# A change to a kernel

A Trainium2 kernel in raw Bass. Each change is traced through the code before it is run; then its result is given, and at the end why.

## The inputs

The reference program's inputs, by name, type and shape:

~~~text
x: float32 [32, 128, 128]
cond_512: float32 [32, 64]
itok_BxS_0_999: int32 [32, 128]
itok_BxS_0_4: int32 [32, 128]
cond_64: float32 [32, 64]
fside_Bx32_0: float32 [32, 32]
mask_BxS_ik0: int32 [32, 128]
L0_cond_k_aff_w: float32 [128, 64]
L0_cond_k_aff_b: float32 [128]
L0_cond_k_w: float32 [128, 128]
L0_cond_k_b: float32 [128]
L0_cond_o_aff_w: float32 [128, 64]
L0_cond_o_aff_b: float32 [128]
L0_cond_o_w: float32 [128, 128]
L0_cond_o_b: float32 [128]
L0_ffn_sim_matrix: float32 [128, 16]
L0_ffn_gates: float32 [16]
L0_ffn_q_proj: float32 [16, 128, 128]
L0_ffn_k_proj: float32 [16, 128, 128]
L0_ffn_v_proj: float32 [16, 128, 128]
L0_ffn_o_proj: float32 [16, 128, 128]
L1_cond_pw_g: float32 [125, 128]
L1_cond_pw_b: float32 [125, 128]
L1_cond_cp_g: float32 [5, 128]
L1_cond_cp_b: float32 [5, 128]
L1_cond_tm_g: float32 [5, 128]
L1_cond_tm_b: float32 [5, 128]
L1_cond_ms_g: float32 [3, 128]
L1_cond_ms_b: float32 [3, 128]
L1_cond_mem_W1: float32 [64, 128]
L1_cond_mem_b1: float32 [128]
L1_cond_mem_W2: float32 [128, 128]
L1_cond_mem_b2: float32 [128]
L1_cond_mem_g: float32 [128]
L1_cond_mem_be: float32 [128]
L1_cond_noi_W1: float32 [64, 128]
L1_cond_noi_b1: float32 [128]
L1_cond_noi_W2: float32 [128, 128]
L1_cond_noi_b2: float32 [128]
L1_cond_noi_g: float32 [128]
L1_cond_noi_be: float32 [128]
L1_cond_res_W1: float32 [32, 128]
L1_cond_res_b1: float32 [128]
L1_cond_res_W2: float32 [128, 128]
L1_cond_res_b2: float32 [128]
L1_cond_res_g: float32 [128]
L1_cond_res_be: float32 [128]
L1_cond_int_W1: float32 [768, 128]
L1_cond_int_b1: float32 [128]
L1_cond_int_W2: float32 [128, 128]
L1_cond_int_b2: float32 [128]
L1_cond_int_g: float32 [128]
L1_cond_int_be: float32 [128]
L1_cond_aw: float32 [6]
L1_ffn_router_w: float32 [8, 128]
L1_ffn_w_gate: float32 [8, 256, 128]
L1_ffn_w_up: float32 [8, 256, 128]
L1_ffn_w_down: float32 [8, 128, 256]
~~~

## The kernel

This version passes the check below. Parts that the changes do not touch are left out, as marked.

~~~python
from contextlib import ExitStack
from itertools import chain
import concourse.bass as bass
from concourse import mybir
F32 = mybir.dt.float32
F32R = mybir.dt.float32r
I32 = mybir.dt.int32
U32 = mybir.dt.uint32
ALU = mybir.AluOpType
ACT = mybir.ActivationFunctionType
AX = mybir.AxisListType.X
P = 128
NBATCH = 32
NTOK = NBATCH * P
TILES = 4
BLK = TILES * P
NBLK = NTOK // BLK
HEADS = 16
HD = P // HEADS
E0 = 16
E1 = 8
HID = 256
GROUP = NBLK // 2
# ... lines 24 to 33 left out
RSQRT_SEED = 0x5F3759DF
NZ0 = NBLK * E0
SECOND_BANK = 5
class Signal:
    def __init__(self, sem, *names):
        self.sem, self.names, self.n = sem, names, 0
        self.place = {name: k for k, name in enumerate(names)}
    def at(self, b, name):
        return self.sem, b * len(self.names) + self.place[name] + 1
    def up(self, b, name):
        self.n += 1
        assert self.at(b, name)[1] == self.n, (name, b, self.n)
        return self.sem, 1
class Once:
    def __init__(self, engine):
        self.engine, self.reached = engine, {}
    def wait_ge(self, sem, value):
        if value > self.reached.get(id(sem), 0):
            self.engine.wait_ge(sem, value)
            self.reached[id(sem)] = value
def view(ap, offset, dims):
    return bass.AP(ap.tensor, ap.offset + offset, [list(ap.ap[0])] + dims)
def bc(ap, n):
    return ap.unsqueeze(2).broadcast_to([P, TILES, n])
def across(ap, n):
    return ap.unsqueeze(1).broadcast_to([P, TILES, n])
def weave(main, *others):
    for _ in main:
        for stage, n in others:
            for _ in range(n):
                next(stage, None)
def finish(*stages):
    while stages:
        stages = [stage for stage in stages if next(stage, False)]
def step(stage, n):
    for _ in range(n):
        next(stage, None)
def col(j):
    return slice(j * P, (j + 1) * P)
def tiles_of(ap):
    return ap.rearrange("p (t f) -> p t f", t=TILES)
def numbered(*stems):
    out = []
    for s in stems:
        out += [s] if isinstance(s, str) else [f"{s[0]}{k}" for k in range(s[1])]
    return out
NORM = ["bn0", "bn1", "bn2", "bn3", "ag0", "ag1", "ag2", "ag3", "eps", "seed",
        "a0", "b0", "y0", "a1", "b1", "y1", "a2", "b2", "y2", "shift"]
OUT_STEPS = [step for j in range(TILES) for step in (f"half{j}", f"whole{j}")]
TERM_STEPS = [step for j in range(TILES) for step in [f"x{j}"] + [f"e{E0 * j + n}" for n in range(E0)]]
XS, KEYS, TURNED, MIRROR, TOP, EXP, VALS, TOTAL, O_TURNED, OUTS, SQUARE, LOGITS = (
    -39, -36, -35, -28, -27, -26, -24, -20, -16, -15, -14, -13)
# ... lines 86 to 97 stand in the diff
def build_program(nc, ins, out):
    with ExitStack() as ctx:
        build(nc, ins, out, ctx)
def build(nc, ins, out, ctx):
    def semaphore(name):
        return ctx.enter_context(nc.semaphore(name))
    def signal(name, *steps):
        return Signal(semaphore(name), *steps)
    def whole(name, shape, dt=F32):
        return ctx.enter_context(nc.sbuf_tensor(name, shape, dt))[:]
    end_word = {"heads": 11712, "projections": 14976, "outputs": 9296, "rings": 6656}
    region = {name: nc.bump_sbuf(4 * words)[0] for name, words in end_word.items()}
    at_word = {}
    def placed(where, layer, name, shape, dt=F32):
        words = 1
        for n in shape[1:]:
            words *= n
        first = at_word.get((where, layer), 0)
        at_word[where, layer] = first + -(-words // 8) * 8
        assert at_word[where, layer] <= end_word[where], (where, name)
        byte = region[where] + 4 * first
        return nc.alloc_sbuf_tensor_at(f"{name}_l{layer}", shape, dt, offset=byte)[:], byte
    def at(where, layer, name, shape, dt=F32):
        return placed(where, layer, name, shape, dt)[0]
    def several(n, where, layer, name, shape, dt=F32):
        return [at(where, layer, f"{name}{k}", shape, dt) for k in range(n)]
    bank = [ctx.enter_context(nc.psum_tensor(f"bank{k}", [P, 512], F32))[:] for k in range(8)]
    banks4 = [tiles_of(b) for b in bank]
    const = whole("const", [P, 272])
    ident, ones, iota = const[:, 0:128], const[:, 128:256], const[:, 256:272]
    sel_raw = whole("sel_raw", [P, E0])
    x1 = whole("x1", [P, NBATCH, P])
    p0 = whole("p0", [P, 298])
    aw = whole("aw", [P, 6])
    p1 = whole("p1", [P, 1833])
    tabs_raw = whole("tabs_raw", [LO + 8, 3, P])
    idval = whole("idval", [LO + 8, 1])
    tok_ids = whole("tok_ids", [P, NBATCH], I32)
    terms = [whole(f"terms{k}", [P, P, E0 // 2 + 1]) for k in range(2)]
    wT = [whole(f"wT{k}", [P, BLK], F32R) for k in range(2)]
    style = whole("style", [P, 2, NBATCH])
    norms = whole("norms", [P, 80])
    H, J, O, R = "heads", "projections", "outputs", "rings"
    z = several(3, R, 0, "z", [P, BLK])
    zh = several(RING, R, 0, "zh", [P, BLK], F32R)
    zl = several(RING, R, 0, "zl", [P, BLK], F32R)
    sel = at(R, 0, "sel", [P, E0, P], F32R)
    wqkv = [at(J, 0, f"wqkv{h}", [P, E0, 3, P], F32R) for h in ("hi", "lo")]
    x0T = several(2, J, 0, "x0T", [P, BLK])
    last_x0T, x0T_last_byte = placed(J, 0, "x0T2", [P, BLK])
    x0T.append(last_x0T)
    lg = tiles_of(bank[7][:, 0:128])[:, :, 0:E0 + 1]
# ... lines 150 to 161 left out
    kT = at(H, 0, "kT", [P, BLK])
    osT = kT
    kk = at(H, 0, "kk", [P, TILES, P + P // 2])
    kd = several(2, H, 0, "kd", [P, TILES, HD, 2 * HEADS])
    prod = at(H, 0, "prod", [P, HEADS, 9, HD])
    dbl = at(H, 0, "dbl", [P, TILES, 2 * HEADS, 7])
    sc = several(2, H, 0, "sc", [P, TILES, HEADS, HEADS])
    mx = at(H, 0, "mx", [P, TILES, HEADS])
    den = several(2, H, 0, "den", [P, TILES, HEADS])
    osum = at(H, 0, "osum", [P, TILES, P])
    av, av_byte = [], []
    for k in range(4):
        ap, byte = placed(H, 0, f"av{k}", [P, QH * HD * HEADS])
# ... lines 175 to 184 left out
    wo = [at(O, 0, f"wo{h}", [P, E0, P], F32R) for h in ("hi", "lo")]
# ... lines 186 to 254 left out
    before = at(H, 1, "before", [P, TILES, E1])
# ... lines 256 to 285 left out
    pw_loaded = [semaphore(f"pw_loaded{k}") for k in range(NBLK)]
    rows_zeroed = [semaphore(f"rows_zeroed{k}") for k in range(2)]
    rows_written = [semaphore(f"rows_written{k}") for k in range(NBLK)]
# ... lines 289 to 300 left out
    keys_act = signal("keys_act", *numbered(("k", 4), "kk0", "kk1", "kd0", "kd1", "dbl0", "dbl1", "mirror", "exp"))
    keys_pe = signal("keys_pe", "keys", "turned")
    prod_dve = signal("prod_dve", "p0", "s0", "p1", "s1", "p2", "s2", "p3", "s3")
# ... lines 304 to 312 left out
    route_dve = signal("route_dve", *numbered(
        "floor0", "floor1", "seed0", "seed1", "a0", "b0", "y0", "z0", "a1", "b1", "y1", "z1", "a2", "b2", "y2", "unit",
        "log", ("top", 4), "top", ("idx", 4), "gate", "none", "less", "pick0", "pick1", "first", "second", "both", "put",
        "mask", "weigh", "sum", "inv", "w", "lo"))
# ... lines 317 to 324 left out
    attn_dve = signal("attn_dve", "max", "scale", "inv", "w_out", "lo")
# ... lines 326 to 329 left out
    cond_dve = signal("cond_dve", *numbered(("w", 6), ("o", 3), ("bn", 3), ("ag", 3), "eps", "seed",
                                            ("n", 9), ("z", 3), "wx0", "wx", "base", ("t", 6), "bias", ("hi", 4),
                                            ("tmp", 4), ("lo", 4), "marks", "filled"))
# ... lines 333 to 361 left out
    def block_at(g, offset, width=1):
        b, k = divmod(g - offset, 16)
        return (b, k) if 0 <= b < NBLK and k < width else (-1, 0)
# ... lines 365 to 399 left out
    def av_terms(b, n):
        j, h0 = QH * n // HEADS, QH * n % HEADS
        return (av[n % 4].rearrange("p (h d s) -> p h d s", h=QH, d=HD),
                view(sc[b % 2][:, j, h0, 0:1], 0, [[HEADS, QH], [0, HD], [1, HEADS]]),
                view(kd[b % 2][:, j, 0, h0:h0 + 1], 0, [[1, QH], [2 * HEADS, HD], [1, HEADS]]))
    def av_on_dve(b, n):
        return b == 0 and n % 4 == 3
    def av_count(b, n):
        pool = sum(not av_on_dve(c, k) for c in range(b + 1) for k in range(16) if (c, k) <= (b, n))
        return pool - 1, 16 * b + n - pool
    def await_av(w, b, n):
        pool, dve = av_count(b, n)
        if av_on_dve(b, n):
            w.wait_ge(*av_made_dve.at(dve, "av"))
        else:
            w.wait_ge(*av_made.at(pool, "av"))
    w_parts = [(0, 3 * P * e, 3 * P) for e in range(E0)] + [(1, 4 * P * k, 4 * P) for k in range(4)]
    def weight_on_dve(c):
        return c % 2 == 0
    def weight_count(c):
        dve = sum(weight_on_dve(k) for k in range(c + 1))
        return c - dve, dve - 1
    def await_weight(w, c):
        pool, dve = weight_count(c)
        if weight_on_dve(c):
            w.wait_ge(*weight_lo_dve.at(dve, "w"))
        else:
            w.wait_ge(*weight_lo.at(pool, "w"))
    def await_weights(w):
        pool, dve = weight_count(len(w_parts) - 1)
        w.wait_ge(*weight_lo.at(pool, "w"))
        w.wait_ge(*weight_lo_dve.at(dve, "w"))
    w_flat = [[h.rearrange("p e i h -> p (e i h)") for h in wqkv], [h.rearrange("p e h -> p (e h)") for h in wo]]
    w_src = [ins["w_qkv"], ins["w_o"]]
    def part1(n):
        return w_raw[:, n, 1, :], wff[:, n, 0, :], wff[:, n, 1, :]
    block = ctx.enter_context(nc.Block())
    @block.tensor
    def _(e):
        w = Once(e)
        def turn(dst, src):
            return e.transpose(dst, src, ident)
        def setup():
            w.wait_ge(loaded["p64"], 16)
            for i in range(2):
                ins_ = e.matmul(bank[6][:, 32 * i:32 * i + 32], p64[:, 128 * i:128 * i + 128], p64[:, 256:288],
                                start=True, stop=True)
            ins_.then_inc(*setup_pe.up(0, "style"))
            w.wait_ge(*setup_dve.at(0, "squares"))
            for i in range(2):
                e.matmul(bank[6][:, 64 + 32 * i:96 + 32 * i], sq_w[:, i, :], sq_style[:, i, :], start=True, stop=True)
            w.wait_ge(loaded["const"], 16)
            e.matmul(bank[6][:, 128:144], ones, sq_sim, start=True, stop=True).then_inc(*setup_pe.up(0, "norm"))
        def keys(b):
# ... lines 454 to 471 stand in the diff
            for j in range(TILES):
                i = turn(bank[7][:, col(j)], osum[:, j, :])
            i.then_inc(*outs_pe.up(b, "turned"))
        def outs(b):
            w.wait_ge(*outs_act.at(b, "s3"))
            e.matmul(bank[7], owT, osT, start=True, stop=True).then_inc(*outs_pe.up(b, "outs"))
        def logits(b):
            x0 = x0T[b % 3]
            w.wait_ge(*outs_act.at(b, "x3"))
            w.wait_ge(*route_act.at(b, "square"))
            w.wait_ge(*setup_dve.at(0, "sn"))
            for j in range(TILES):
                e.matmul(bank[7][:, 32 * j:32 * j + E0], x0[:, col(j)], sn, start=True, stop=True)
                i = e.matmul(bank[7][:, 32 * j + E0:32 * j + E0 + 1], x0sq[:, col(j)], ones[:, 0:1], start=True,
                             stop=True)
            i.then_inc(*route_pe.up(b, "logits"))
        def weights_turned(b):
            w.wait_ge(*route_dve.at(b, "lo"))
            for j in range(TILES):
                i = turn(bank[7][0:LO + E0, col(j)], whl[b % 2][:, j, :])
            i.then_inc(*route_pe.up(b, "turned"))
        def spread(n):
            b, k = divmod(n, E0)
            w.wait_ge(*setup_dve.at(0, "sel"))
            w.wait_ge(*route_act.at(b, "wT"))
            if n >= 1:
                w.wait_ge(*z_made.at(n - 1, "z"))
            e.matmul(bank[3], sel[:, k, :], wT[b % 2], start=True, stop=True).then_inc(
                *spread_made.up(n, "z"))
        def project_hi(n):
            b, k = divmod(n, E0)
            if b == 0:
                await_weight(w, k)
            w.wait_ge(*z_rounded.at(n, "z"))
            for i in range(3):
                if b > 0 and k == 0:
                    w.wait_ge(*attn_act.at(b - 1, f"q{i}"))
                e.matmul(bank[i], wqkv[0][:, k, i, :], zh[n % RING], start=k == 0, stop=False)
                e.matmul(bank[i], wqkv[1][:, k, i, :], zh[n % RING], start=False, stop=False)
        def project_lo(n):
            k = n % E0
            w.wait_ge(*z_split.at(n, "z"))
            for i in range(3):
                ins_ = e.matmul(bank[i], wqkv[0][:, k, i, :], zl[n % RING], start=False, stop=k == E0 - 1)
                if k == E0 - 1 and i < 2:
                    ins_.then_inc(*qk_ready.up(n // E0, ("q", "k")[i]))
            ins_.then_inc(*projected.up(n, "z"))
        def scores(b):
# ... lines 520 to 525 stand in the diff
                w.wait_ge(*feat_act.at(0, "s3"))
            for j in range(TILES):
                i = e.matmul(bank[6][:, col(j)], qT[0][:, col(j)], qT[1][:, col(j)], start=True, stop=True)
            i.then_inc(*attn_pe.up(b, "scores"))
        def p_turned(b):
            w.wait_ge(*attn_act.at(b, "p3"))
            for j in range(TILES):
                i = turn(bank[6][:, col(j)], pexp[:, j, :])
            i.then_inc(*attn_pe.up(b, "p_turned"))
        def v_turned(b):
            w.wait_ge(*attn_act.at(b, "pT"))
            for j in range(TILES):
                i = turn(bank[6][:, col(j)], qT[2][:, col(j)])
            i.then_inc(*attn_pe.up(b, "v_turned"))
        def values(b):
            w.wait_ge(*attn_act.at(b, "vT"))
            for j in range(TILES):
                i = e.matmul(bank[6][:, col(j)], v_tok[:, j, :], pT[:, col(j)], start=True, stop=True)
            i.then_inc(*attn_pe.up(b, "values"))
        def project_out(b, k):
            j, four = k // 4, k % 4
            es = slice(4 * four, 4 * four + 4)
            ob = out_bank(b, k)
            await_weights(w)
            w.wait_ge(*attn_dve.at(b, "lo"))
            n = 16 * b + k - (1 if b > SECOND_BANK or b == SECOND_BANK and k > 0 else 2)
            if n >= 0:
                w.wait_ge(*out_act.at(n // 16, f"e{4 * (n % 16) + 3}"))
            hi, lo = oh[b % 2][:, col(j)], ol[b % 2][:, col(j)]
            e.matmul(ob, hi, wo[0][:, es, :], start=True, stop=False)
            e.matmul(ob, hi, wo[1][:, es, :], start=False, stop=False)
            e.matmul(ob, lo, wo[0][:, es, :], start=False, stop=True).then_inc(*out_pe.up(b, f"g{k}"))
        def cond_first():
            w.wait_ge(*attn_dve.at(NBLK - 4, "lo"))
            w.wait_ge(loaded["pm64"], 16)
            w.wait_ge(loaded["pm32"], 16)
            for i, (wt, s) in enumerate(cond_in):
                ins_ = e.matmul(bank[6][:, 32 * i:32 * i + 32], wt, s, start=True, stop=True)
            ins_.then_inc(*cond_pe.up(0, "first"))
        def cond_second():
            w.wait_ge(*cond_act.at(0, "h2"))
            for i in range(3):
                ins_ = e.matmul(bank[6][0:NBATCH, 128 * i:128 * i + 128], mlp_h[:, i, :], mlp_W2[i], start=True,
                                stop=True)
            ins_.then_inc(*cond_pe.up(0, "second"))
        def cond_turned():
            w.wait_ge(*cond_dve.at(0, "z2"))
            for i in range(3):
                ins_ = e.transpose(bank[6][:, 32 * i:32 * i + 32], mlp_o[:, i, :], ident[0:NBATCH, 0:NBATCH])
            ins_.then_inc(*cond_pe.up(0, "turned"))
        def cond_base():
            w.wait_ge(*cond_act.at(0, "T2"))
            for i in range(3):
# ... lines 579 to 585 left out
        def turned_1(b):
            if b > 1:
                w.wait_ge(*feat_act.at(b - 1, "s3"))
            elif b == 1:
                w.wait_ge(*route_act.at(NBLK - 1, "wT"))
            else:
                w.wait_ge(*attn_dve.at(NBLK - 3, "lo"))
            w.wait_ge(*norm_act.at(b, "n1z3"))
            for j in range(TILES):
                i = turn(feat_bank(b)[:, col(j)], z1[:, j, :])
            i.then_inc(*feat_pe.up(b, "t1"))
        def turned_2(b):
            w.wait_ge(*feat_act.at(b, "f1"))
            w.wait_ge(*out_dve.at(b, "whole3"))
            for j in range(TILES):
                i = turn(feat_bank(b)[:, col(j)], x1[:, TILES * b + j, :])
            i.then_inc(*feat_pe.up(b, "t2"))
        def turned_0(b):
            w.wait_ge(*feat_dve.at(b, "g1"))
            w.wait_ge(*norm_act.at(b, "n2z3"))
            for j in range(TILES):
                i = turn(feat_bank(b)[:, col(j)], z2[:, j, :])
# ... lines 608 to 614 left out
        def mix_begin(b):
            if not own_mix(b):
                w.wait_ge(*feat_dve.at(b, "g0"))
            elif not own_mix(b - 1):
# ... lines 619 to 650 left out
        def second(b):
# ... lines 652 to 658 left out
            for j in range(TILES):
                i = e.matmul(y_bank(b)[:, col(j)], s1T[:, col(j)], W2, start=False, stop=j == TILES - 1)
            i.then_inc(*feat_pe.up(b, "h2"))
        def y_turned(b):
            w.wait_ge(*norm3_act.at(b, "z3"))
            for j in range(TILES):
                i = turn(y_bank(b)[:, col(j)], h2[:, j, :])
            i.then_inc(*y_pe.up(b, "turned"))
        def router(b):
            w.wait_ge(*y_act.at(b, "second"))
            w.wait_ge(*y_act.at(b, "y"))
            for j in range(TILES):
                i = e.matmul(choice_bank(b)[:, E1 * j:E1 * (j + 1)], yT[:, col(j)], routerT, start=True, stop=True)
            i.then_inc(*y_pe.up(b, "router"))
        def rows_turned(b):
            w.wait_ge(*y_act.at(b, "y"))
            for j in range(TILES):
                i = turn(y_bank(b)[:, col(j)], yT[:, col(j)])
# ... lines 677 to 687 left out
        def tile_turned(t):
# ... lines 689 to 692 left out
            turn(bank[0][:, 0:P], xs[t % XS_RING][:, 0:P]).then_inc(*xs_turned.up(t, "t"))
# ... lines 694 to 698 left out
        def tile_gate(t):
# ... lines 700 to 707 left out
            hi, lo = (wff[:, expert_of[t], i, 0:2 * HID] for i in range(2))
            e.matmul(both, xh[t % 2], hi, start=True, stop=False)
            e.matmul(both, xh[t % 2], lo, start=False, stop=False)
# ... lines 711 to 714 left out
        def hidden_turned(t):
# ... lines 716 to 718 left out
            for i in range(2):
                ins_ = turn(bank[6][:, col(i)], hp[t % 2][:, col(i)])
            ins_.then_inc(*h_turned.up(t, "t"))
        def tile_down(t):
            hi, lo = (wff[:, expert_of[t], i, 2 * HID:3 * HID] for i in range(2))
# ... lines 724 to 726 left out
            if t == 0:
                w.wait_ge(*out_act.at(NBLK - 1, "e63"))
            to = bank[4][:, 0:P]
            for i in range(2):
                c = col(i)
                e.matmul(to, hh[t % 2][:, c], hi[:, :, c], start=i == 0, stop=False)
                e.matmul(to, hh[t % 2][:, c], lo[:, :, c], start=False, stop=False)
            w.wait_ge(*h_lo.at(t, "t"))
            for i in range(2):
                c = col(i)
# ... lines 737 to 739 left out
        for g in range(FIRST, END):
            out_block, out_step = block_at(g, PROJ_OUT, 16)
# ... lines 742 to 751 left out
            due(g, SCORES, scores)
            due(g, PT, p_turned)
            due(g, VT, v_turned)
            due(g, PV, values)
# ... lines 756 to 761 left out
            if g == MLP:
                cond_first()
            if g == MLP + 1:
                cond_second()
            if g == MLP + 3:
                cond_turned()
            if g == MLP + 4:
                cond_base()
            if g == MLP + 6:
# ... lines 771 to 789 left out
            cond_due(g, F2, turned_2)
            cond_due(g, TAB, lambda b: table(b, 2))
            cond_due(g, TAB + 1, lambda b: table(b, 1))
            cond_due(g, F0, turned_0)
            cond_due(g, TAB0, lambda b: table(b, 0))
            mix_due(g)
    @block.vector
    def _(e):
        w = Once(e)
        def rsqrt(sig, r, name, x, a, y):
            e.tensor_scalar(y.bitcast(I32), x.bitcast(I32), -0.5, float(RSQRT_SEED), ALU.mult, ALU.add).then_inc(
                *sig.up(r, "seed"))
            w.wait_ge(*sig.at(r, "seed"))
            for k in range(3):
                e.scalar_tensor_tensor(out=a, in0=y, scalar=-0.5, in1=y, op0=ALU.mult, op1=ALU.mult).then_inc(
                    *sig.up(r, f"{name}{3 * k}"))
                w.wait_ge(*sig.at(r, f"{name}{3 * k}"))
                e.tensor_tensor(a, a, x, ALU.mult).then_inc(*sig.up(r, f"{name}{3 * k + 1}"))
                w.wait_ge(*sig.at(r, f"{name}{3 * k + 1}"))
                e.scalar_tensor_tensor(out=x if k == 2 else y, in0=a, scalar=1.5, in1=y, op0=ALU.add,
                                       op1=ALU.mult).then_inc(*sig.up(r, f"{name}{3 * k + 2}"))
                w.wait_ge(*sig.at(r, f"{name}{3 * k + 2}"))
        def setup():
            w.wait_ge(loaded["p0"], 16)
            e.tensor_tensor(sq_w[:, 0, :], kwT, kwT, ALU.mult)
            e.tensor_tensor(sq_w[:, 1, :], owT, owT, ALU.mult)
            e.tensor_tensor(sq_sim, sim, sim, ALU.mult)
            w.wait_ge(*setup_pe.at(0, "style"))
            for i, b in enumerate((k_aff_b, o_aff_b)):
                ins_ = e.tensor_scalar(style[:, i, :], bank[6][:, 32 * i:32 * i + 32], b, None, ALU.add)
            ins_.then_inc(*setup_dve.up(0, "style"))
            w.wait_ge(*setup_dve.at(0, "style"))
            e.tensor_tensor(sq_style, style, style, ALU.mult).then_inc(*setup_dve.up(0, "squares"))
            w.wait_ge(*setup_pe.at(0, "norm"))
            e.tensor_scalar(norms[:, 0:64], bank[6][:, 64:128], 1e-8, None, ALU.add)
            e.tensor_scalar(norms[:, 64:80], bank[6][:, 128:144], 1e-24, None, ALU.max).then_inc(
                *setup_dve.up(0, "added"))
            w.wait_ge(*setup_dve.at(0, "added"))
            rsqrt(setup_dve, 0, "n", norms, *(nrm_tmp[:, i, :] for i in range(2)))
            e.tensor_tensor(sn, sim, norms[:, 64:80], ALU.mult).then_inc(*setup_dve.up(0, "sn"))
            w.wait_ge(*setup_act.at(0, "tanh"))
            e.tensor_scalar(sig_gates[:, 0, :], sig_gates[:, 1, :], 0.5, 0.5, ALU.mult, ALU.add).then_inc(
                *setup_dve.up(0, "sig"))
            e.tensor_reduce(aw_tmp[:, 0, 0:1], aw_rows, AX, ALU.max).then_inc(*setup_dve.up(0, "awmax"))
            w.wait_ge(*setup_dve.at(0, "awmax"))
            e.tensor_scalar(aw_tmp[:, 1, :], aw_rows, aw_tmp[:, 0, 0:1], None, ALU.subtract).then_inc(
                *setup_dve.up(0, "awless"))
            w.wait_ge(*setup_act.at(0, "awexp"))
            e.reciprocal(aw_tmp[:, 3, 1:2], aw_tmp[:, 3, 0:1]).then_inc(*setup_dve.up(0, "awinv"))
            w.wait_ge(*setup_dve.at(0, "awinv"))
            e.tensor_scalar(aw, aw_tmp[:, 2, :], aw_tmp[:, 3, 1:2], None, ALU.mult).then_inc(*setup_dve.up(0, "aw"))
            w.wait_ge(loaded["sel"], 16)
            e.tensor_copy(sel, sel_raw.unsqueeze(2).broadcast_to([P, E0, P])).then_inc(*setup_dve.up(0, "sel"))
# ... lines 843 to 854 stand in the diff
            w.wait_ge(*prod_dve.at(b, f"p{j}"))
            e.tensor_reduce(sc[b % 2][:, j, :, 0:9], prod, AX, ALU.add).then_inc(*prod_dve.up(b, f"s{j}"))
        def top_score(b):
            s = sc[b % 2]
            w.wait_ge(*keys_act.at(b, "mirror"))
            if b > 0:
                w.wait_ge(*keys_dve.at(b - 1, "less"))
            e.tensor_reduce(mx, s, AX, ALU.max).then_inc(*keys_dve.up(b, "top"))
            w.wait_ge(*keys_dve.at(b, "top"))
            e.tensor_tensor(s, s, view(mx, 0, [[HEADS, TILES], [1, HEADS], [0, HEADS]]), ALU.subtract).then_inc(
                *keys_dve.up(b, "less"))
        def total(b):
            w.wait_ge(*keys_act.at(b, "exp"))
            if b > 1:
                w.wait_ge(*vals_dve.at(b - 2, "scaled"))
            e.tensor_reduce(den[b % 2], sc[b % 2], AX, ALU.add).then_inc(
                *total_dve.up(b, "total"))
            w.wait_ge(*total_dve.at(b, "total"))
            e.reciprocal(den[b % 2], den[b % 2]).then_inc(*total_dve.up(b, "inverse"))
        def av_product(b, n):
            dst, p, v = av_terms(b, n)
            k = av_count(b, n)[1]
            w.wait_ge(*keys_act.at(b, "exp"))
            if n >= 4:
                w.wait_ge(*vals_dve.at(b, f"r{n - 4}"))
            e.tensor_tensor(dst, p, v, ALU.mult).then_inc(*av_made_dve.up(k, "av"))
        def weight(c):
            which, first, width = w_parts[c]
            hi, lo = (h[:, first:first + width] for h in w_flat[which])
            w.wait_ge(*weight_hi.at(c, "w"))
            e.tensor_tensor(lo, stage[c % 4][:, 0:width], hi.bitcast(F32), ALU.subtract).then_inc(
                *weight_lo_dve.up(weight_count(c)[1], "w"))
        def add_shifts(b, n):
            j, h0 = QH * n // HEADS, QH * n % HEADS
            await_av(w, b, n)
            if b > 0:
                w.wait_ge(*outs_pe.at(b - 1, "turned"))
            e.tensor_reduce(osum[:, j, HD * h0:HD * (h0 + QH)].rearrange("p (h d) -> p h d", d=HD),
                            av[n % 4].rearrange("p (h d s) -> p h d s", s=HEADS, d=HD), AX, ALU.add).then_inc(
                *vals_dve.up(b, f"r{n}"))
        def scale_values(b):
            on = osum.rearrange("p t (h d) -> p t h d", d=HD)
            w.wait_ge(*vals_dve.at(b, "r15"))
            w.wait_ge(*total_dve.at(b, "inverse"))
            e.tensor_tensor(on, on, den[b % 2].unsqueeze(3).broadcast_to([P, TILES, HEADS, HD]), ALU.mult).then_inc(
                *vals_dve.up(b, "scaled"))
        def inverse_norms(b):
            s = route_dve
            w.wait_ge(*route_pe.at(b, "logits"))
            for k, to in enumerate((sq_p, sq_s)):
                e.tensor_scalar(to, lg[:, :, E0], 1e-24, None, ALU.max).then_inc(*s.up(b, f"floor{k}"))
                yield True
# ... lines 907 to 972 left out
            e.tensor_tensor(ways, ways, second_way, ALU.add).then_inc(*s.up(b, "both"))
# ... lines 974 to 997 left out
        def weights_lo(b):
            w.wait_ge(*route_act.at(b, "hi"))
            wp = whl[b % 2]
            e.tensor_tensor(wp[:, :, LO:LO + E0], w_bank, wp[:, :, 0:E0], ALU.subtract).then_inc(
                *route_dve.up(b, "lo"))
# ... lines 1003 to 1009 left out
        def attention_top(b):
            w.wait_ge(*attn_pe.at(b, "scores"))
            if b > 0:
                w.wait_ge(*attn_dve.at(b - 1, "lo"))
            e.tensor_reduce(sm[:, 0, :], banks4[6], AX, ALU.max).then_inc(*attn_dve.up(b, "max"))
            w.wait_ge(*attn_dve.at(b, "max"))
            e.tensor_scalar(sm[:, 1, :], sm[:, 0, :], -P ** -0.5, None, ALU.mult).then_inc(*attn_dve.up(b, "scale"))
        def attention_weights(b):
            w.wait_ge(*attn_act.at(b, "p3"))
            e.reciprocal(sm[:, 3, :], sm[:, 2, :]).then_inc(*attn_dve.up(b, "inv"))
            w.wait_ge(*attn_dve.at(b, "inv"))
# ... lines 1021 to 1023 left out
            e.tensor_tensor(w_out[b % 2], w_tok[b % 3], bc(sm[:, 3, :], E0), ALU.mult).then_inc(
                *attn_dve.up(b, "w_out"))
        def values_lo(b):
# ... lines 1027 to 1029 left out
            e.tensor_tensor(ol[b % 2], bank[6], oh[b % 2].bitcast(F32), ALU.subtract).then_inc(
                *attn_dve.up(b, "lo"))
# ... lines 1032 to 1047 left out
        def cond_sum():
            w.wait_ge(*keys_pe.at(NBLK - 1, "keys"))
# ... lines 1050 to 1072 left out
        def cond_base():
# ... lines 1074 to 1078 left out
            for k, (src, at_, width) in enumerate(((cp_bT, 0, 5), (tm_bT, 0, 5), (ms_bT, 5, 3))):
                for o in (0, LO):
                    e.tensor_copy(tabT[:, k, o + at_:o + at_ + width], src).then_inc(*s.up(0, f"t{n}"))
# ... lines 1082 to 1085 left out
        def cond_tables():
            s = cond_dve
            w.wait_ge(*s.at(0, "bias"))
            w.wait_ge(*outs_pe.at(NBLK - 1, "outs"))
# ... lines 1090 to 1096 left out
            for k in range(4):
                e.tensor_tensor(tabs[0][LO:LO + 8, k, :], raws[k][LO:LO + 8, :],
                                tabs[1][LO:LO + 8, k, :].bitcast(F32), ALU.subtract).then_inc(*s.up(0, f"lo{k}"))
# ... lines 1100 to 1104 left out
        def split_part(n):
            raw, hi, lo = part1(n)
            w.wait_ge(*ff_hi.at(n, "w"))
            e.tensor_tensor(lo, raw, hi.bitcast(F32), ALU.subtract).then_inc(*ff_lo_dve.up(n // 2, "w"))
# ... lines 1109 to 1142 left out
        def norm_x(b):
            w.wait_ge(*outs_pe.at(NBLK - 1, "outs"))
# ... lines 1145 to 1173 left out
        def choose(b):
# ... lines 1175 to 1195 left out
            e.tensor_tensor(chosen, view(iota, 0, [[0, 2], [0, TILES], [1, E1]]),
# ... lines 1197 to 1205 left out
        def choice_weights(b):
# ... lines 1207 to 1210 left out
            elif b == 1:
                w.wait_ge(*route_act.at(NBLK - 1, "wT"))
# ... lines 1213 to 1216 left out
        def place(b):
# ... lines 1218 to 1221 left out
            elif b > 0:
# ... lines 1223 to 1325 left out
        for g in range(FIRST, END):
# ... lines 1327 to 1331 left out
            due(g, SCORES, attention_top)
            due(g, W_OUT, attention_weights)
            due(g, V_SPLIT, values_lo)
            step(route, 3)
            b, k = block_at(g, PROJ_OUT + 1, 16)
# ... lines 1337 to 1357 left out
            if g == AW:
                cond_weights()
            if g == MLP + 2:
                cond_norm()
            if g == MLP + 3:
                cond_sum()
            if g == MLP + 5:
                cond_base()
            if g == MLP + 7:
                cond_bias()
            if g == TABLES:
# ... lines 1369 to 1372 left out
            weave(tile_due(g, 0, tile_rest), (norm_3, 5), (norm_1, 5), (choice, 6))
            weave(tile_due(g, 0, tile_dest), (norm_3, 2), (norm_1, 2), (choice, 2))
            weave(tile_due(g, 1, hide), (norm_3, 5), (norm_1, 5), (norm_2, 5), (choice, 6), (placing, 2))
            weave(tile_due(g, 2, hidden_rest), (norm_3, 5), (norm_1, 5), (norm_2, 5), (choice, 6), (placing, 2))
            finish(norm_3, norm_2, norm_1, choice, cond_due(g, PLACE + 1, choice_weights), placing)
            finish(cond_due(g, F1, one_hot), cond_due(g, TAB, lambda b: table_scaled(b, 2)),
                   cond_due(g, TAB + 1, lambda b: table_scaled(b, 1)),
                   cond_due(g, TAB0, lambda b: table_scaled(b, 0)))
            for group in range(2):
                if g == COND_AT[GROUP * group + GROUP - 1] + PLACE:
                    finish(map_tiles(group))
            for i in range(GROUP):
                if g == TILES_AT[1] + ADD_A + 4 * i:
                    finish(add_result(i))
                if g == TILES_AT[1] + ADD_B:
                    finish(add_result(GROUP + i))
            n = g - PARTS
            if 0 <= n < E1 and n % 2 == 0:
                finish(split_part(n))
    @block.scalar
    def _(e):
        w = Once(e)
        def setup():
            w.wait_ge(loaded["p0"], 16)
            e.activation(sig_gates[:, 1, :], gates_rows, ACT.Tanh, bias=0.0, scale=0.5).then_inc(
                *setup_act.up(0, "tanh"))
        def setup_exp():
            w.wait_ge(*setup_dve.at(0, "awless"))
            e.activation(aw_tmp[:, 2, :], aw_tmp[:, 1, :], ACT.Exp, bias=0.0, scale=1.0,
                         accum_out=aw_tmp[:, 3, 0:1]).then_inc(*setup_act.up(0, "awexp"))
        def weight(c):
            which, first, width = w_parts[c]
            w.wait_ge(w_loaded[c % 4], 16 * (c // 4 + 1))
            e.activation(w_flat[which][0][:, first:first + width], stage[c % 4][:, 0:width], ACT.Copy).then_inc(
                *weight_hi.up(c, "w"))
        def inputs_scaled(b):
            w.wait_ge(xT_loaded[b % 2], 16 * (b // 2 + 1))
            w.wait_ge(*setup_dve.at(0, "style"))
            if b > 0:
                w.wait_ge(*keys_pe.at(b - 1, "keys"))
            for j in range(TILES):
                c = TILES * b + j
                e.activation(xsT[:, col(j)], xT[b % 2][:, col(j)], ACT.Copy, bias=0.0,
                             scale=style[:, 0, c:c + 1]).then_inc(*in_act.up(b, f"x{j}"))
        def keys_out(b):
            w.wait_ge(*keys_pe.at(b, "keys"))
            w.wait_ge(*setup_dve.at(0, "n8"))
            for j in range(TILES):
                c = TILES * b + j
                e.activation(kT[:, col(j)], bank[7][:, col(j)], ACT.Identity, scale=demod[0][:, c:c + 1],
                             bias=k_b).then_inc(*keys_act.up(b, f"k{j}"))
        def keys_copied(b):
            w.wait_ge(*keys_pe.at(b, "turned"))
# ... lines 1426 to 1432 stand in the diff
                w.wait_ge(*av_made.at(pool, "av"))
# ... lines 1434 to 1440 stand in the diff
            w.wait_ge(*prod_dve.at(b, "s3"))
            if b > 0:
                w.wait_ge(*keys_act.at(b - 1, "mirror"))
            for i in range(2):
                e.activation(dbl[:, :, HEADS * i:HEADS * (i + 1), :], s[:, :, :, 1:8], ACT.Copy).then_inc(
                    *keys_act.up(b, f"dbl{i}"))
            w.wait_ge(*keys_act.at(b, "dbl1"))
            e.activation(s[:, :, :, 9:16], view(dbl, 69, [[7 * 32, TILES], [7, HEADS], [6, 7]]),
                         ACT.Copy).then_inc(*keys_act.up(b, "mirror"))
        def exponents(b):
            w.wait_ge(*keys_dve.at(b, "less"))
            e.activation(sc[b % 2], sc[b % 2], ACT.Exp, bias=0.0, scale=HD ** -0.5).then_inc(*keys_act.up(b, "exp"))
        def outs_scaled(b):
            w.wait_ge(*outs_pe.at(b, "turned"))
            if b > 0:
                w.wait_ge(*outs_pe.at(b - 1, "outs"))
            for j in range(TILES):
                c = TILES * b + j
                e.activation(osT[:, col(j)], bank[7][:, col(j)], ACT.Copy, bias=0.0,
                             scale=style[:, 1, c:c + 1]).then_inc(*outs_act.up(b, f"s{j}"))
        def outs_out(b):
            w.wait_ge(*outs_pe.at(b, "outs"))
            if b > 2:
                w.wait_ge(*z_made.at(E0 * (b - 2) - 1, "z"))
            for j in range(TILES):
                c = TILES * b + j
                e.activation(x0T[b % 3][:, col(j)], bank[7][:, col(j)], ACT.Identity, scale=demod[1][:, c:c + 1],
                             bias=o_b).then_inc(*outs_act.up(b, f"x{j}"))
        def square(b):
            w.wait_ge(*outs_act.at(b, "x3"))
            if b > 0:
                w.wait_ge(*route_pe.at(b - 1, "logits"))
            if b > 2:
                w.wait_ge(*attn_pe.at(b - 3, "values"))
            e.activation(x0sq, x0T[b % 3], ACT.Square).then_inc(*route_act.up(b, "square"))
        def route_exp(b):
            w.wait_ge(*route_dve.at(b, "less"))
            if b > 0:
                w.wait_ge(*route_dve.at(b - 1, "weigh"))
            e.activation(grown, less, ACT.Exp).then_inc(*route_act.up(b, "exp"))
        def weights_hi(b):
            w.wait_ge(*zeroed.at(0, "whl1"))
            w.wait_ge(*route_dve.at(b, "w"))
            if b > 2:
                w.wait_ge(*attn_dve.at(b - 3, "w_out"))
            e.activation(w_tok[b % 3], w_bank, ACT.Copy).then_inc(*route_act.up(b, "tok"))
            if b > 1:
                w.wait_ge(*route_pe.at(b - 2, "turned"))
            e.activation(whl[b % 2][:, :, 0:E0].bitcast(F32R), w_bank, ACT.Copy).then_inc(
                *route_act.up(b, "hi"))
        def weights_copied(b):
            w.wait_ge(*route_pe.at(b, "turned"))
# ... lines 1493 to 1496 left out
            e.activation(wT[b % 2][0:LO + E0, :], bank[7][0:LO + E0, :], ACT.Copy).then_inc(*route_act.up(b, "wT"))
        def round_z(n):
# ... lines 1499 to 1501 left out
            e.activation(zh[n % RING], z[n % 3], ACT.Copy).then_inc(*z_rounded.up(n, "z"))
        def attention_in(b):
# ... lines 1504 to 1507 left out
            for i in range(3):
                w.wait_ge(*(qk_ready.at(b, ("q", "k")[i]) if i < 2 else projected.at(E0 * b + E0 - 1, "z")))
                e.activation(qT[i], bank[i], ACT.Copy).then_inc(*attn_act.up(b, f"q{i}"))
        def soft(b):
            w.wait_ge(*attn_dve.at(b, "scale"))
            if b > 0:
                w.wait_ge(*attn_pe.at(b - 1, "values"))
            for j in range(TILES):
                e.activation(pexp[:, j, :], bank[6][:, col(j)], ACT.Exp, scale=P ** -0.5, bias=sm[:, 1, j:j + 1],
                             accum_out=sm[:, 2, j:j + 1]).then_inc(*attn_act.up(b, f"p{j}"))
        def p_copied(b):
            w.wait_ge(*attn_pe.at(b, "p_turned"))
            w.wait_ge(*route_pe.at(min(b + 2, NBLK - 1), "logits"))
            if b > 0:
                w.wait_ge(*attn_pe.at(b - 1, "values"))
            e.activation(pT, bank[6], ACT.Copy).then_inc(*attn_act.up(b, "pT"))
        def v_copied(b):
            w.wait_ge(*attn_pe.at(b, "v_turned"))
            e.activation(v_tok.rearrange("p t h -> p (t h)"), bank[6], ACT.Copy).then_inc(*attn_act.up(b, "vT"))
        def values_hi(b):
# ... lines 1528 to 1530 left out
            e.activation(oh[b % 2], bank[6], ACT.Copy).then_inc(*attn_act.up(b, "hi"))
        def weigh_out(b, k):
            j, four = k // 4, k % 4
            ob = out_bank(b, k)
            w.wait_ge(*attn_dve.at(b, "w_out"))
# ... lines 1536 to 1538 left out
            if four == 0:
                w.wait_ge(loaded["x1"], 16)
                e.activation(terms[0][:, :, E0 // 2], x1[:, TILES * b + j, :], ACT.Copy).then_inc(
                    *out_act.up(b, f"x{j}"))
            w.wait_ge(*out_pe.at(b, f"g{k}"))
            for i in range(4):
                n = 4 * four + i
                e.activation(terms[four // 2][:, :, n % 8], ob[:, col(i)], ACT.Copy, bias=0.0,
                             scale=w_out[b % 2][:, j, n:n + 1]).then_inc(*out_act.up(b, f"e{4 * k + i}"))
        def cond_hidden():
            w.wait_ge(*cond_pe.at(0, "first"))
            w.wait_ge(loaded["p1"], 16)
            w.wait_ge(*keys_pe.at(NBLK - 1, "keys"))
# ... lines 1552 to 1559 left out
        def weight1(n):
            raw, hi, _ = part1(n)
            w.wait_ge(ff_loaded[n], 16)
            e.activation(hi, raw, ACT.Copy).then_inc(*ff_hi.up(n, "w"))
# ... lines 1564 to 1576 left out
        def normalised_out(b):
# ... lines 1578 to 1580 left out
            for j in range(TILES):
                e.activation(h2[:, j, :], y_bank(b)[:, col(j)], ACT.Identity, scale=rstd[1][:, 2, j:j + 1],
                             bias=rstd[1][:, 3, j:j + 1]).then_inc(*norm3_act.up(b, f"z{j}"))
        def features_1(b):
# ... lines 1585 to 1587 left out
            e.activation(fT[1], feat_bank(b), ACT.Copy).then_inc(*feat_act.up(b, "f1"))
        def features_0(b):
            w.wait_ge(*feat_pe.at(b, "t0"))
            e.activation(fT[0], feat_bank(b), ACT.Copy).then_inc(*feat_act.up(b, "f0"))
        def features_2(b):
            w.wait_ge(*feat_pe.at(b, "t2"))
            e.activation(fT[2], feat_bank(b), ACT.Copy).then_inc(*feat_act.up(b, "f2"))
        def mlp_in(b):
# ... lines 1596 to 1599 left out
            for j in range(TILES):
                c = TILES * b + j
                e.activation(s1T[:, col(j)], mix_bank(b)[:, col(j)], ACT.Silu, bias=base[:, c:c + 1]).then_inc(
# ... lines 1603 to 1614 left out
        def rows_copied(b):
# ... lines 1616 to 1618 left out
            elif b == 1:
                w.wait_ge(*route_act.at(NBLK - 1, "wT"))
            for k, step in enumerate(("first", "second")):
                e.activation(yx[b % 2][:, :, k, 0:P], tiles_of(y_bank(b)), ACT.Copy).then_inc(*y_act.up(b, step))
        def tile_rounded(t):
# ... lines 1624 to 1626 left out
            e.activation(xh[t % 2], bank[0][:, 0:P], ACT.Copy).then_inc(*xs_hi.up(t, "t"))
# ... lines 1628 to 1632 left out
        def hidden_rounded(t):
# ... lines 1634 to 1636 left out
            e.activation(hh[t % 2], bank[6][:, 0:HID], ACT.Copy).then_inc(*h_hi.up(t, "t"))
        def result(t):
# ... lines 1639 to 1641 left out
            e.activation(res[t % RES_RING], bank[4][:, 0:P], ACT.Copy, bias=0.0,
# ... lines 1643 to 1645 left out
        for g in range(FIRST, END):
            due(g, QT, attention_in)
# ... lines 1648 to 1655 left out
            due(g, SOFT, soft)
            due(g, PT, p_copied)
            due(g, VT, v_copied)
            due(g, PV, values_hi)
# ... lines 1660 to 1666 left out
            b, k = block_at(g, PROJ_OUT, 16)
            if b >= 0:
                weigh_out(b, k)
            if g == MLP + 1:
                cond_hidden()
            if g == MLP + 4:
                cond_copied()
            if 0 <= g - PARTS < E1:
                weight1(g - PARTS)
# ... lines 1676 to 1698 left out
    def _(e):
        w = Once(e)
        def weight(c):
            which, first, width = w_parts[c]
            hi, lo = (h[:, first:first + width] for h in w_flat[which])
            w.wait_ge(*weight_hi.at(c, "w"))
            e.tensor_tensor(lo, stage[c % 4][:, 0:width], hi.bitcast(F32), ALU.subtract).then_inc(
                *weight_lo.up(weight_count(c)[0], "w"))
        def av_product(b, n):
            dst, p, v = av_terms(b, n)
            w.wait_ge(*keys_act.at(b, "exp"))
# ... lines 1710 to 1718 left out
        def tables_zeroed():
            w.wait_ge(*keys_pe.at(NBLK - 1, "keys"))
# ... lines 1721 to 1737 left out
        def rows(b):
# ... lines 1739 to 1741 left out
            elif b == 1:
                w.wait_ge(*route_act.at(NBLK - 1, "wT"))
# ... lines 1744 to 1754 left out
        def split_part(n):
            raw, hi, lo = part1(n)
            w.wait_ge(*ff_hi.at(n, "w"))
            e.tensor_tensor(lo, raw, hi.bitcast(F32), ALU.subtract).then_inc(*ff_lo.up(n // 2, "w"))
# ... lines 1759 to 1768 left out
        for g in range(FIRST, END):
# ... lines 1770 to 1778 left out
            if g == MLP:
                tables_zeroed()
            if g == TABLES:
                w.wait_ge(*outs_pe.at(NBLK - 1, "outs"))
# ... lines 1783 to 1794 left out
            if 0 <= g - PARTS < E1 and (g - PARTS) % 2 == 1:
                split_part(g - PARTS)
    @block.sync
    def _(e):
# ... lines 1799 to 1803 left out
        def load_weight(c):
            which, first, width = w_parts[c]
            if c >= 4:
                await_weight(w, c - 4)
            e.dma_start(stage[c % 4][:, 0:width], w_src[which][:, first:first + width]).then_inc(w_loaded[c % 4], 16)
# ... lines 1809 to 1831 left out
        def load_parts(b):
            last = MTILES * (b // GROUP + 1) - 1
            w.wait_ge(*out_dve.at(NBLK - 1, "whole3"))
# ... lines 1835 to 1861 left out
        for b in range(2, NBLK):
# ... lines 1863 to 1867 left out
        w.wait_ge(*keys_pe.at(NBLK - 1, "keys"))
        e.dma_start(pm64, ins["pm64"]).then_inc(loaded["pm64"], 16)
        e.dma_start(pm32, ins["pm32"]).then_inc(loaded["pm32"], 16)
        w.wait_ge(*outs_pe.at(NBLK - 1, "outs"))
# ... lines 1872 to 1874 left out
        for g in range(MLP, END):
            if g == PARTS - 1:
# ... lines 1877 to 1888 left out
        for b in range(GROUP, NBLK):
            load_parts(b)
        for b in range(GROUP, NBLK):
            store(b)
        e.wait_ge(out_written, 16 * NBLK)
def layout(np, v):
# ... lines 1895 to 1930 left out
    token, tile = np.arange(NTOK).reshape(NBLK * TILES, P).T, np.arange(MTILES)
# ... lines 1932 to 1964 left out
~~~

## The check

Each version is built for the chip and then run in the instruction-level simulator with its race detector on. The run must end, and the outputs must be finite and agree with the reference within bounds. A version can fail by a data race, a semaphore race, a deadlock, NaN or inf, wrong values, a read of memory that it has not written, or a refusal by the build. The simulator fills memory that was never written with NaN and refuses most reads of bytes that still belong to an earlier tile.

## Change 1, to the kernel above

~~~diff
--- before.py
+++ after.py
@@ -86,12 +86,12 @@
 UNIT, BEST, MASK, GATE_EXP, WEIGH, W_HI, SPLIT, WT = -12, -11, -10, -9, -8, -7, -6, -5
 PROD = (-34, -32, -31, -30)
 SUM = (-33, -31, -30, -29)
-QT, SCORES, SOFT, PT, W_OUT, VT, PV, V_SPLIT, PROJ_OUT = 16, 17, 18, 19, 20, 20, 21, 22, 23
+QT, SCORES, SOFT, PT, W_OUT, VT, PV, V_SPLIT, PROJ_OUT = 16, 19, 20, 21, 22, 22, 23, 24, 25
 WSPLIT = -38
 STATS1, Z1, PN, F1, F2, STATS2, TAB, Z2, F0, TAB0, MIX, H2, STATS3, Z3, YT, ROWS, COPIES, ROUTER, CHOOSE, RANK, PLACE, SORT = (
     0, 1, 2, 2, 3, 4, 4, 5, 6, 7, 8, 9, 10, 11, 12, 13, 14, 15, 15, 16, 16, 18)
 COND_AT = (102, 110, 118, 126, 136, 144, 152, 160)
-AW, MLP, TABLES, PARTS = 40, 87, 98, 129
+AW, MLP, TABLES, PARTS = 40, 89, 98, 129
 TILES_AT = (150, 189)
 ADD_A, ADD_B = 14, MTILES + 4
 FIRST, END = XS, TILES_AT[1] + MTILES + 8
@@ -454,18 +454,23 @@
             if b > 1:
                 w.wait_ge(*route_act.at(b - 2, "wT"))
             elif b == 1:
-                w.wait_ge(*keys_act.at(0, "kd1"))
+                w.wait_ge(*keys_act.at(0, "k3"))
             w.wait_ge(loaded["p0"], 16)
             w.wait_ge(*in_act.at(b, "x3"))
             e.matmul(bank[7], kwT, xsT, start=True, stop=True).then_inc(*keys_pe.up(b, "keys"))
         def keys_turned(b):
             w.wait_ge(*keys_act.at(b, "k3"))
-            for j in range(TILES):
-                i = turn(bank[7][:, col(j)], kT[:, col(j)])
+            if b > 3:
+                w.wait_ge(*attn_dve.at(b - 4, "lo"))
+            elif b > 0:
+                w.wait_ge(*prod_dve.at(b - 1, "p3"))
+                w.wait_ge(*keys_act.at(b - 1, "kd1"))
+            for j in range(TILES):
+                i = turn(bank[6][:, col(j)], kT[:, col(j)])
             i.then_inc(*keys_pe.up(b, "turned"))
         def values_turned(b):
             if b + 1 < NBLK:
-                w.wait_ge(*keys_act.at(b + 1, "kd1"))
+                w.wait_ge(*keys_act.at(b + 1, "k3"))
             else:
                 w.wait_ge(*route_act.at(b - 1, "wT"))
             w.wait_ge(*vals_dve.at(b, "scaled"))
@@ -520,6 +525,9 @@
             w.wait_ge(*attn_act.at(b, "q2"))
             if b > 0:
                 w.wait_ge(*attn_dve.at(b - 1, "lo"))
+            if b + 3 < NBLK:
+                w.wait_ge(*prod_dve.at(b + 3, "p3"))
+                w.wait_ge(*keys_act.at(b + 3, "kd1"))
             if b == NBLK - 3:
                 w.wait_ge(*cond_dve.at(0, "bias"))
             elif b == NBLK - 2:
@@ -843,12 +851,12 @@
         def product(b, j):
             k0 = kk[:, j, 0:P]
             if j == 0:
-                w.wait_ge(*keys_act.at(b, "kk1"))
+                w.wait_ge(*keys_act.at(b, "kd1"))
                 if b > 0:
                     w.wait_ge(*prod_dve.at(b - 1, "s3"))
             else:
                 w.wait_ge(*prod_dve.at(b, f"s{j - 1}"))
-            e.tensor_tensor(prod, view(k0, 0, [[HD, HEADS], [0, 9], [1, HD]]),
+            e.tensor_tensor(prod, view(bank[6][:, col(j)], 0, [[HD, HEADS], [0, 9], [1, HD]]),
                             view(k0, 0, [[HD, HEADS], [HD, 9], [1, HD]]), ALU.mult).then_inc(
                 *prod_dve.up(b, f"p{j}"))
         def score_sum(b, j):
@@ -1426,7 +1434,7 @@
             if b > 0:
                 w.wait_ge(*prod_dve.at(b - 1, "p3"))
             for i, width in enumerate((P, P // 2)):
-                e.activation(kk[:, :, i * P:i * P + width], banks4[7][:, :, 0:width], ACT.Copy).then_inc(
+                e.activation(kk[:, :, i * P:i * P + width], banks4[6][:, :, 0:width], ACT.Copy).then_inc(
                     *keys_act.up(b, f"kk{i}"))
             if b > 1:
                 pool, dve = av_count(b - 2, 15)
@@ -1434,7 +1442,7 @@
                 w.wait_ge(*av_made_dve.at(dve - 1, "av"))
             for i in range(2):
                 e.activation(kd[b % 2][:, :, :, HEADS * i:HEADS * (i + 1)],
-                             bank[7].rearrange("p (t h d) -> p t d h", t=TILES, d=HD), ACT.Copy).then_inc(
+                             bank[6].rearrange("p (t h d) -> p t d h", t=TILES, d=HD), ACT.Copy).then_inc(
                     *keys_act.up(b, f"kd{i}"))
         def mirror(b):
             s = sc[b % 2]
~~~

### Trace

1. The hunks in order.
- Schedule: `SCORES` to `PROJ_OUT` move two slots later (17 to 19, up to 23 to 25); `QT` stays 16.
- `MLP` goes from 87 to 89; `TABLES` stays 98.
- `keys(1)` waits `k3` of block 0, not `kd1` (bank 7).
- `keys_turned` writes bank 6, not bank 7, with new waits on `lo` (b-4), or `p3` and `kd1` (b-1).
- `values_turned` waits `k3` of b+1, not `kd1` (bank 7).
- `scores` gains waits on `p3` and `kd1` of b+3 (bank 6).
- `product` waits `kd1`, not `kk1`, and takes its first input from bank 6.
- `keys_copied` reads bank 6 for `kk` and `kd`.

2. Slots. Block b runs a stage at g = 16b + offset. Bank 6 in a middle trip: `values_lo(b)` at 16b+24; `keys_turned(b+4)` at 16(b+4)-35 = 16b+29; products at 16b+30, 32, 33, 34; `scores(b+1)` at 16b+35. The key window 29 to 34 fits between `lo` at 24 and the next scores at 35.

3. Can the new waits deadlock? `scores(0)` at g=19 waits `p3` of block 3, at 48-30 = 18, and `kd1` of block 3 at g=13; both are earlier. `scores(4)` at 83 waits `p3` of block 7 at 82. `keys_turned(4)` at 29 waits `lo` of block 0 at 24; `keys_turned(7)` at 77 waits `lo` of block 3 at 72. `keys_turned(1)` at -19 waits `p3` of block 0 at -30. Each new wait points to a lower g. `cond_first` at 89 waits `lo` of block 4, now 64+24 = 88, so the shift of `MLP` matches.

4. Bank 6, PE write against earlier readers. For b = 1 to 3, `p3` and `kd1` of b-1 cover the DVE and ACT reads. For b > 3, `lo` of b-4 follows `scores(b-4)`, which waited `p3` and `kd1` of block b-1 on PE; the chain covers them. The wait of `values_lo` on `hi` is left out and unchanged. For b = 0 the earlier readers are the DVE `setup` reads of bank 6. `keys_out` waits `setup_dve.at(0, "n8")`, which follows the waited `added`, and `keys_turned` waits `k3`; that line orders them. `scores(5..7)` have no key window before them, since b+3 ≥ 8.

5. Bank 6, ACT against DVE. The Trainium skill, "PSUM — Partial Sum Buffer", states that two engines reading one bank and quadrant at once collide. `product(b,0)` now waits `kd1`, the last ACT read, which also follows `keys_pe` `turned`. `attention_top(b)` waits `scores`, behind `p3`. The operand is legal: one PSUM fp32 input, and `k0` in SBUF. `view` keeps dim 0 and reads 16×8 = 128 columns inside `col(j)`, equal to `kk[:, j, 0:P]`.

6. Bank 7. `keys(b)` writes it, `keys_out(b)` is now its only reader, so `k3` is the last read. `keys(1)` waits `k3` of block 0; `values_turned(b)` waits `k3` of b+1. The bank itself stays ordered.

7. What else did the old `kd1` wait of `values_turned` order? `osT = kT`: one SBUF buffer. PE reads it in `keys_turned(b+1)` (`turn(..., kT[:, col(j)])`); ACT writes it in `outs_scaled(b)`. That write waits `outs_pe.at(b, "turned")`. On PE `keys_turned(b+1)` is at 16b-19 and `values_turned(b)` at 16b-16, later. The same PSUM page states that matmuls start and complete in program order, so that increment follows the reads. Besides, `keys_copied(b+1)` at 16b-19 on ACT waits `keys_pe.at(b+1, "turned")` before `outs_scaled(b)` is reached. That wait orders the read before the write directly. The ACT write `k0..k3` to ACT write `s0..s3` is ordered through `k3`, PE and `turned`.

8. `kT` in the other direction. `keys_out(b+2)` writes it after `outs(b)` has read it: `keys(b+2)` waits `wT` of b, far downstream of `outs(b)`. For `keys_out(1)`: is the write ordered after the reads of `keys_turned(0)`? Before, `keys(1)` waited `kd1` of block 0. Now `keys(1)` waits `k3` in its place, but ACT ran `keys_copied(0)` at -35 with `w.wait_ge(*keys_pe.at(0, "turned"))`, and `keys_out(1)` comes at -20 in the same stream. The wait precedes the write.

9. The conditioning stage, in bank 6. `cond_first` 89, `cond_second` 90, `cond_turned` 92, `cond_base` 93, DVE `cond_base` 94, a PE step at MLP+6 = 95, `cond_bias` 96, tables 98. `scores(5)` is at 80+19 = 99 and waits `bias` (96). Before: bias 94, scores 97, tables 98. Now `cond_tables` on DVE at 98 comes before `attention_top(5)` at 99. It waits `outs` of block 7, at 112-15 = 97, lower than 98, so no cycle arises. The last key window ends at 82, ahead of `lo` of block 4 at 88. What `cond_tables` overwrites is placed in omitted lines.

10. The later stages did not move: `COND_AT`, `PARTS`, `TILES_AT`. `turned_1(0)` at 102+F1 = 104 waits `lo` of block 5, now at 80+24 = 104 (before 102). On DVE `values_lo` is near the top of the trip and depends on `values(5)` at 103, so PE at 104 is released within the slot. `scores(6)` at 96+19 = 115 waits `feat_act` `s3` of block 0; the `Silu` of `mlp_in` lies near 102+MIX = 110 to 111, earlier. Does conditioning block 1, starting at 110, meet attention in bank 6? `turned_1(1)` waits `wT` of block 7, which concerns bank 7; `feat_bank`, `mix_bank` and `y_bank` are left out.

11. Output projection. Block b now spans 16b+25 to 16b+40; block 7 ends at 152 on PE, and the DVE sum with `PROJ_OUT + 1` at 153. `turned_2(b)` waits `whole3` of b, issued at 16b+41: block 0 at 41 against 105, block 7 at 153 against 163. `tile_down(0)` waits `e63` of block 7, issued at 152; tiles start from 150 plus a stage offset. At least gate and hidden stages precede it, but the offset and the ACT order are in omitted lines. `out_bank` and its `SECOND_BANK` switch are also left out; the switch for block 5 falls near 105 to 106, two slots later than before.

12. Two more shifted reuses. `weights_hi(b)` at 16b-7 waits `w_out` of b-3, at 16b-26. `square(b)` at 16b-14 waits `values(b-3)` at 16b-25. `p_copied(b)` at 16b+21 waits `logits(b+2)` at 16b+19; `square(b+3)` at 16b+34 waits `values(b)` at 16b+23. `attention_in(b+1)` at 16b+32 follows `v_turned(b)` at 16b+22. All point backwards.

13. Weighing. No printed line gives a race or a cycle. The remaining risk is a deadlock or bank overlap between the shifted attention and the unmoved late stages, decided in omitted lines. The riskiest new access is the DVE read of bank 6 in `product`, closed by `w.wait_ge(*keys_act.at(b, "kd1"))` before it and by the `p3` waits in `scores` and `keys_turned` after it. The forecast is a pass.

Verdict before the run: it passes the check (chance of passing: 72 in 100).

### Result

The version passed the check. It also gave the right result on a Trainium2 chip.

## Why change 1 passed

A near version failed with a data race:

~~~text
PsumBankConflict: PSUM bank conflict (core 0): DVE READ(bank6) and the earlier Activation READ(bank6) both use PSUM bank 6, partitions 0-31, and nothing orders them: the earlier instruction is Activation instruction #17 and engine DVE is only synchronized with Activation instructions through #15.
Prior Instruction I-12386 : ACT Activation out=[dt.float32@kd0_l0_84_set+16:[[1024, 128], [32, 32], [1, 16]]] in=[dt.float32@bank6_set:[[512, 128], [128, 4], [1, 8], [8, 16]], 0, 1, 0] func=ActivationFunctionType.Copy  update:S[keys_act]++1
[cut]
~~~

From that version to this one:

~~~diff
--- before.py
+++ after.py
@@ -852,5 +852,5 @@
             k0 = kk[:, j, 0:P]
             if j == 0:
-                w.wait_ge(*keys_act.at(b, "kk1"))
+                w.wait_ge(*keys_act.at(b, "kd1"))
                 if b > 0:
                     w.wait_ge(*prod_dve.at(b - 1, "s3"))
~~~

The change moves the turned keys into PSUM bank 6 and makes VectorE read them there: `product` now takes `view(bank[6][:, col(j)], ...)` as its first input. ScalarE reads the same bank four times in `keys_copied`, for `kk0`, `kk1`, `kd0` and `kd1`. The Trainium skill, "PSUM — Partial Sum Buffer", gives the deciding rule: two engines on one bank and quadrant at once collide, reads against reads included. So `product` must wait for ScalarE's last read, and `w.wait_ge(*keys_act.at(b, "kd1"))` does that.

The near version kept `kk1`. Its message names a DVE read of bank6 against I-12386, an Activation copy into `kd0_l0_84_set+16`. Offset 16 is `HEADS * i` for `i = 1`, the `kd1` copy. DVE is synchronized through #15 and that copy is #17, two instructions later, matching `kd0` and `kd1` after `kk1`. The DVE instruction is cut from the message; it is likely the first multiply of `product`. Message and skill page agree.

In the original kernel `kk1` was enough: both inputs of `product` came from `kk` in SBUF, so `product` touched no PSUM bank. Later TensorE writes to bank 6 are held back by the `p3` and `kd1` waits in `keys_turned` and `scores`.

The trace in hindsight. The forecast was right. Step 5 decided it: it named the read-against-read rule and the `kd1` wait, the one line in which the near version differs.

Some steps rested on left-out lines: step 2 (the slot of each stage), step 4 (the wait of `values_lo` on `hi`), steps 9 to 11 (`cond_tables`, `feat_bank`, `out_bank`, tile offsets). Step 10 guessed the slot of `mlp_in`. The pass settles step 13's doubt for the checked run: no deadlock and no bank conflict with the unmoved late stages was reported. The chip run also gave the right result.

To carry over. When a change turns an engine's SBUF input into a direct PSUM read, check that the read is ordered after the last access any other engine makes to that bank and quadrant, reads included, not only after the copy whose data it used before.
